# A change to a kernel

A Trainium2 kernel in Tile for eight cores. Each change is traced through the code before it is run; then its result is given, and at the end why.

## The inputs

From the reference program:

~~~python
kernel_name = 'mk_conv_seq_d2_conv_nhwc64_3f072b'
~~~

The reference program's inputs, by name, type and shape, before any split over the cores:

~~~text
x: bfloat16 [2, 256, 64, 64]
L0_conv_w_theta: bfloat16 [128, 256]
L0_conv_b_theta: bfloat16 [128]
L0_conv_w_phi: bfloat16 [128, 256]
L0_conv_b_phi: bfloat16 [128]
L0_conv_w_g: bfloat16 [128, 256]
L0_conv_b_g: bfloat16 [128]
L0_conv_w_out: bfloat16 [256, 128]
L0_conv_b_out: bfloat16 [256]
L1_conv_norm1_g: bfloat16 [256]
L1_conv_norm1_b: bfloat16 [256]
L1_conv_qkv_w: bfloat16 [768, 256]
L1_conv_qkv_b: bfloat16 [768]
L1_conv_rpb_table: bfloat16 [225, 8]
L1_conv_proj_w: bfloat16 [256, 256]
L1_conv_proj_b: bfloat16 [256]
L1_conv_gaze_w: bfloat16 [9, 9, 1, 256]
L1_conv_gaze_b: bfloat16 [256]
L1_conv_norm2_g: bfloat16 [256]
L1_conv_norm2_b: bfloat16 [256]
L1_conv_fc1_w: bfloat16 [1024, 256]
L1_conv_fc1_b: bfloat16 [1024]
L1_conv_fc2_w: bfloat16 [256, 1024]
L1_conv_fc2_b: bfloat16 [256]
~~~

## The kernel

This version passes the check below.

~~~python
import numpy as np
import ml_dtypes
import concourse.bass as bass
from concourse import mybir
from concourse.kernels.custom_comms.mesh import tile_mesh_allgather_device, tile_mesh_alltoall_device
BF = mybir.dt.bfloat16
F32 = mybir.dt.float32
ALU = mybir.AluOpType
AF = mybir.ActivationFunctionType
AX = mybir.AxisListType
GROUPS = [list(range(8))]
UNIT = 904
RATE = 430
SWITCH = 107
LAG = 200
def input_shard_spec():
    return {"L1_conv_gaze_w": (None, None, None, ("core_a", "core_b", "hbm"))}
def _perm_tables():
    ident = np.eye(128, dtype=np.float32)
    J = np.zeros((128, 128), np.float32)
    for par in range(2):
        for x in range(64):
            nx, wx = divmod(x, 8)
            J[par * 64 + 63 - (wx * 8 + nx), par * 64 + x] = 1
    return np.stack([ident, J], axis=1).astype(ml_dtypes.bfloat16)
def kernel(tc, ins, outs):
    nc = tc.nc
    with nc.allow_non_contiguous_dma("layout loads"), nc.allow_low_precision("bf16 compute"):
        _Kernel(tc, ins, outs).run()
class _Kernel:
    def __init__(self, tc, ins, outs):
        self.tc, self.nc, self.ins, self.out = tc, tc.nc, ins, outs[0]
    def run(self):
        tc = self.tc
        from contextlib import ExitStack
        with ExitStack() as st:
            P = lambda **k: st.enter_context(tc.tile_pool(**k))
            self.c1 = P(name="c1", bufs=1)
            self.w2 = P(name="w2", bufs=2)
            self.w4 = P(name="w4", bufs=4)
            self.dr = P(name="dr", bufs=1, space=bass.MemoryType.DRAM)
            self.ps = P(name="ps", bufs=2, space=bass.MemoryType.PSUM)
            self.pa = P(name="pa", bufs=1, space=bass.MemoryType.PSUM)
            self.rr = 0
            self.tail = False
            self.chains = []
            self.credit = 0.0
            self.now = 0.0
            self.clk = {}
            self.banks = [0.0, 0.0]
            self.used = 0
            self.kv = [[], []]
            self.a0 = [None, None]
            self.L = [dict(b=0), dict(b=1)]
            PE, ACT, DVE = mybir.EngineType.PE, mybir.EngineType.Activation, mybir.EngineType.DVE
            self.setup_a()
            self.theta(0)
            for _ in self.proj_chunk(0):
                pass
            with tc.manual_schedule(engines={PE, ACT, DVE}):
                self.body()
    def body(self):
        parts = [(0, 0, 4), (0, 4, 2), (0, 6, 2), (1, 0, 4), (1, 4, 2), (1, 6, 2)]
        ev = {k[:2]: dict(done=False, t=0.0) for k in parts}
        pj = self.chain(self.proj_gen())
        sc = self.chain(self.setup_c(), pj)
        po = self.chain(self.proj_own(), pj)
        th = self.chain(self.theta_gen(1), po)
        s00 = self.chain(self.stage1(0, 0, 4), ev[0, 0], sc)
        sd = self.chain(self.setup_d(), sc, th)
        s04 = self.chain(self.stage1(0, 4, 2), ev[0, 4], sc)
        s06 = self.chain(self.stage1(0, 6, 2, send=0), ev[0, 6], sc, s04)
        a0 = self.chain(self.attn(0), s00, s04, s06)
        c0 = self.chain(self.conv(0), s00, s06)
        p0 = [self.chain(self.proj(0, q), a0, c0, pri=3) for q in range(2)]
        s10 = self.chain(self.stage1(1, 0, 4), ev[1, 0], s06, pri=1)
        s14 = self.chain(self.stage1(1, 4, 2, send=0), ev[1, 4], s10, pri=1)
        im = self.chain(self.start_image(), s14, c0, pri=1)
        s16 = self.chain(self.stage1(1, 6, 2, send=1), ev[1, 6], pri=0)
        m0 = [self.chain(self.mlp_h(0, q), ev[1, 6], p0[q], pri=4) for q in range(2)]
        a1 = self.chain(self.attn(1), s16, s14, *m0, pri=2)
        c1 = self.chain(self.conv(1), s16, im, pri=1)
        for q in range(2):
            self.chain(self.mlp_o(0, q), m0[q], pri=5)
        for q in range(2):
            p = self.chain(self.proj(1, q), a1, c1, pri=0)
            h = self.chain(self.mlp_h(1, q), p, pri=1)
            self.chain(self.mlp_o(1, q), h, pri=2)
        self.stream(parts, ev, {1: [pj], 3: [po, sc, th]})
        self.tail = True
        self.drain()
    def start_image(self):
        yield dict(lat=3000)
        self.image(1, 0)
        yield dict(dve=900)
    def chain(self, gen, *after, pri=0):
        c = dict(gen=gen, after=after, done=False, t=0.0, ready=0.0, last=None, pri=pri)
        self.chains.append(c)
        return c
    def able(self, c):
        return all(d["done"] for d in c["after"])
    def start_time(self, c):
        return max([c["ready"]] + [d["t"] for d in c["after"]])
    def advance(self, c, now):
        self.used = 0
        try:
            cost = c["gen"].send(c["last"])
        except StopIteration:
            c["done"] = True
            self.chains.remove(c)
            return 0
        t = now
        tb = None
        for k, v in cost.items():
            if k == "lat":
                t += v
            elif k == "until":
                pass
            elif k == "bg":
                self.clk["pool"] = max(self.clk.get("pool", 0), t) + v
            else:
                t = max(self.clk.get(k, 0), t) + v
                self.clk[k] = t
                if k != "pe" and tb is None:
                    tb = t
        for _ in range(self.used):
            self.banks.pop(0)
            self.banks.append(tb or t)
        c["t"] = c["last"] = t
        c["ready"] = cost.get("until", t + LAG)
        return cost.get("pe", 0)
    def step(self, rate):
        self.now += UNIT
        self.credit = min(self.credit + rate, 700.0)
        first = True
        while self.credit > 0:
            for c in self.chains:
                if (self.able(c) and self.start_time(c) <= self.now and self.banks[0] <= self.now + 200
                        and self.clk.get("dve", 0) <= self.now + 1200):
                    break
            else:
                return
            if first:
                self.credit -= SWITCH
            first = False
            self.credit -= self.advance(c, self.now)
    def drain(self, only=None):
        while self.chains:
            cs = [c for c in self.chains if self.able(c) and (only is None or c in only)]
            if not cs:
                break
            t = max(min(self.start_time(c) for c in cs), self.clk.get("pe", 0))
            c = min((c for c in cs if self.start_time(c) <= t), key=lambda c: c["pri"])
            self.advance(c, self.start_time(c))
    def bank(self, dtype=F32):
        n = 512 if dtype == F32 else 1024
        self.used += 1
        if not self.tail:
            return self.ps.tile([128, n], dtype, tag="ox", name="ox")
        self.rr += 1
        which = self.rr % 3
        if which == 0:
            return self.ps.tile([128, n], dtype, tag="ox", name="ox")
        if which == 1:
            return self.pa.tile([128, n], dtype, tag="acc%d" % (self.rr // 3 % 2), name="oxa")
        return self.ps.tile([128, n], dtype, tag="S", name="oxs")
    def transposes(self, blocks, evac):
        nc = self.nc
        t = self.bank(BF)
        for i, a in enumerate(blocks):
            nc.tensor.transpose(t[:, i * 128:(i + 1) * 128], a, self.ident)
        evac(t[:, :len(blocks) * 128])
    def setup_a(self):
        nc, ins, c1 = self.nc, self.ins, self.c1
        tab = nc.inline_tensor(_perm_tables(), name="permtab")
        pt = c1.tile([128, 2, 128], BF, name="permt")
        nc.scalar.dma_start(out=pt[:], in_=tab[:, :, :])
        self.ident, self.J = pt[:, 0, :], pt[:, 1, :]
        wn = {}
        for nm in ("theta", "phi", "g"):
            wn[nm] = c1.tile([128, 256], BF, name="wn_" + nm)
            nc.scalar.dma_start(out=wn[nm][:], in_=ins["L0_conv_w_" + nm][:, :])
        self.bbc = {}
        for nm in ("theta", "phi"):
            t = c1.tile([128, 128], BF, name="bbc_" + nm)
            nc.scalar.dma_start(out=t[:], in_=ins["L0_conv_b_" + nm][:].partition_broadcast(128))
            self.bbc[nm] = t
        t = c1.tile([128, 1], BF, name="bg")
        nc.scalar.dma_start(out=t[:], in_=ins["L0_conv_b_g"][:].unsqueeze(1))
        self.load_x()
        self.load_w()
        self.setup_b()
        self.mhalf = c1.tile([128, 4], F32, name="mhalf")
        nc.vector.memset(self.mhalf[:], -0.5)
        self.wT = {}
        for nm in ("theta", "phi", "g"):
            wt = c1.tile([128, 2, 128], BF, name="wt_" + nm)
            self.transposes([wn[nm][:, k * 128:(k + 1) * 128] for k in range(2)],
                            lambda p, wt=wt: nc.vector.tensor_copy(wt[:].rearrange("p a b -> p (a b)"), p))
            self.wT[nm] = wt
        self.bg = c1.tile([128, 1], F32, name="bg32")
        nc.vector.tensor_copy(self.bg[:], t[:])
    def load_x(self):
        nc = self.nc
        pid = nc.sync.partition_id()
        xs = self.ins["x"].rearrange("b (k p) h w -> b p k h w", p=128)
        xt = [self.c1.tile([128, 2, 8, 64], BF, name="xo%d" % b) for b in range(2)]
        for k in range(2):
            nc.sync.dma_start(out=xt[0][:, k], in_=xs[0][:, k, bass.ds(pid * 8, 8), :])
        self.xo = [t[:].rearrange("p k h w -> p k (h w)") for t in xt]
        self.xk = []
        xk = self.c1.tile([128, 8, 2, 512], BF, tag="big", name="xk")
        for q in range(8):
            t = xk[:, q]
            nc.sync.dma_start(out=t, in_=xs[0][:, :, q * 8:(q + 1) * 8, :].rearrange("p k h w -> p k (h w)"))
            self.xk.append(t)
        for k in range(2):
            nc.sync.dma_start(out=xt[1][:, k], in_=xs[1][:, k, bass.ds(pid * 8, 8), :])
    def theta(self, b):
        for _ in self.theta_gen(b):
            pass
    def theta_gen(self, b):
        nc = self.nc
        if b == 0:
            self.thT = []
        thT = self.c1.tile([128, 8, 128], BF, name="thT%d" % b)
        self.thT.append(thT)
        xo = self.xo[b]
        for half in range(2):
            p = self.bank()
            for h in range(4):
                for k in range(2):
                    r = half * 4 + h
                    for d in range(2):
                        nc.tensor.matmul(p[d * 64:d * 64 + 64, h * 128:(h + 1) * 128], xo[:, k, r * 64:(r + 1) * 64],
                                         self.wT["theta"][:, k, :], start=(k == 0), stop=(k == 1))
            nc.vector.tensor_tensor(thT[:, half * 4:half * 4 + 4], p[:].rearrange("p (a c) -> p a c", a=4),
                                    self.bbc["theta"][:].unsqueeze(1).to_broadcast([128, 4, 128]), ALU.add)
            yield dict(pe=430, dve=600)
    def keys_values(self, x, ph, g):
        nc = self.nc
        p = self.bank()
        for i in range(4):
            for k in range(2):
                nc.tensor.matmul(p[:, i * 128:(i + 1) * 128], x[:, k, i * 128:(i + 1) * 128],
                                 self.wT["phi"][:, k, :], start=(k == 0), stop=(k == 1))
        nc.vector.tensor_tensor(ph, p[:].rearrange("p (a c) -> p a c", a=4),
                                self.bbc["phi"][:].unsqueeze(1).to_broadcast([128, 4, 128]), ALU.add)
        yield dict(pe=430, dve=600, until=0)
        p = self.bank()
        for k in range(2):
            nc.tensor.matmul(p[:], self.wT["g"][:, k, :], x[:, k, :], start=(k == 0), stop=(k == 1))
        nc.vector.memset(g[:, :, 64:65], 1.0)
        nc.vector.tensor_scalar(g[:, :, 0:64], p[:].rearrange("p (a c) -> p a c", a=8), self.bg[:], None, ALU.add)
        yield dict(pe=430, dve=680, until=0)
    def proj_chunk(self, q):
        if q == 0:
            self.kv0 = self.c1.tile([128, 8, 1032], BF, tag="kv0", name="kv0")
        kv = self.kv0[:, q]
        ph = kv[:, 0:512].rearrange("p (a c) -> p a c", a=4)
        g = kv[:, 512:1032].rearrange("p (a c) -> p a c", a=8)
        self.kv[0].append((ph, g))
        yield from self.keys_values(self.xk[q], ph, g)
    def proj_gen(self):
        for q in range(1, 8):
            yield from self.proj_chunk(q)
    def proj_own(self):
        own = self.c1.tile([128, 1032], BF, name="kvown")
        yield from self.keys_values(self.xo[1], own[:, 0:512].rearrange("p (a c) -> p a c", a=4),
                                   own[:, 512:1032].rearrange("p (a c) -> p a c", a=8))
        ev = self.c1.tile([128, 8, 1032], BF, tag="big", name="kvall")
        tile_mesh_allgather_device(self.tc, ev[:], own[:], "R p f -> S p R f", replica_groups=GROUPS)
        for q in range(8):
            self.kv[1].append((ev[:, q, 0:512].rearrange("p (a c) -> p a c", a=4),
                               ev[:, q, 512:1032].rearrange("p (a c) -> p a c", a=8)))
    def stream(self, parts, ev, need):
        nc = self.nc
        units = [(p, u) for p in parts for u in range(32 * p[2] // 4)]
        pend = []
        acc = {}
        def av(p, u, P):
            b, r0, nr = p
            npr = 4 // nr
            if u == 0:
                acc[p] = [self.pa.tile([128, nr, 65], F32, tag="acc%d" % r, name="acc") for r in range(2)]
            for pr in range(npr):
                for j in range(2):
                    h = (u * npr + pr) * 2 + j
                    g = self.kv[b][h // 8][1]
                    for nt in range(nr):
                        for r in range(2):
                            nc.tensor.matmul(acc[p][r][:, nt, :], P[r * 64:(r + 1) * 64, j, (pr * nr + nt) * 128:(pr * nr + nt + 1) * 128],
                                             g[r * 64:(r + 1) * 64, h % 8, :], start=(h == 0 and nt == 0),
                                             stop=(h == 63 and nt == nr - 1), skip_group_check=True)
            if u == 8 * nr - 1:
                self.finish_part(p, acc.pop(p), ev[p[:2]])
        for n, (p, u) in enumerate(units):
            b, r0, nr = p
            npr = 4 // nr
            if u == 0:
                if need.get(parts.index(p)):
                    self.drain(need[parts.index(p)])
                if r0 == 0:
                    self.a0[b] = self.c1.tile([128, 8, 65], F32, name="a0_%d" % b)
                    self.L[b]["oT"] = self.c1.tile([128, 8, 64], BF, name="oT%d" % b)
            S = self.ps.tile([128, 2, 512], F32, tag="S", name="S")
            for pr in range(npr):
                for r in range(2):
                    h = (u * npr + pr) * 2 + r
                    ph = self.kv[b][h // 8][0]
                    nc.tensor.matmul(S[:, r, pr * nr * 128:(pr + 1) * nr * 128], ph[r * 64:(r + 1) * 64, (h % 8) // 2, :],
                                     self.thT[b][r * 64:(r + 1) * 64, r0:r0 + nr].rearrange("p a c -> p (a c)"), start=True, stop=True)
            P = self.w4.tile([128, 2, 512], BF, name="P")
            nc.scalar.activation(P[:].rearrange("p a c -> p (a c)"), S[:].rearrange("p a c -> p (a c)"), AF.Exp)
            pend.append((p, u, P))
            if len(pend) > 2:
                av(*pend.pop(0))
            if not any(q == 8 * o[2] - 1 for o, q, _ in pend[:2]) or n == len(units) - 1:
                self.step(RATE)
            else:
                self.now += UNIT
                self.credit += RATE
        for it in pend:
            av(*it)
    def finish_part(self, p, acc, event):
        nc = self.nc
        b, r0, nr = p
        rs = slice(r0, r0 + nr)
        a0 = self.a0[b]
        nc.vector.tensor_copy(a0[:, rs], acc[0][:])
        nc.vector.tensor_tensor(a0[:, rs], a0[:, rs], acc[1][:], ALU.add)
        rl = self.w2.tile([128, 4, 1], F32, name="rl")
        nc.vector.reciprocal(rl[:, 0:nr], a0[:, rs, 64:65])
        nc.vector.tensor_tensor(self.L[b]["oT"][:, rs, :], a0[:, rs, 0:64], rl[:, 0:nr].to_broadcast([128, nr, 64]), ALU.mult)
        event["done"] = True
        event["t"] = self.clk["dve"] = max(self.clk.get("dve", 0), self.now) + 1100
    def col(self, name, n):
        t = self.c1.tile([128, n], BF, name="cb_" + name)
        self.nc.sync.dma_start(out=t[:], in_=self.ins[name][:].rearrange("(k p) -> p k", p=128))
        return t
    def bcast(self, name, off, n):
        t = self.c1.tile([128, n], BF, name="bc_" + name)
        self.nc.sync.dma_start(out=t[:], in_=self.ins[name][off:off + n].partition_broadcast(128))
        return t
    def setup_b(self):
        nc, ins, c1 = self.nc, self.ins, self.c1
        dma = nc.sync.dma_start
        self.kbd = [c1.tile([128, 2, 8, 4, 64], BF, name="kbd%d" % b) for b in range(2)]
        self.hmask = c1.tile([128, 4], F32, name="hmask")
        nc.vector.memset(self.hmask[:], 0.0)
        for hh in range(4):
            nc.vector.memset(self.hmask[hh * 32:hh * 32 + 32, hh:hh + 1], 1.0)
        self.kbm = c1.tile([128, 2, 4], F32, name="kbm")
        self.vbd = c1.tile([128, 8, 4, 64], BF, name="vbd")
        nc.gpsimd.memset(self.vbd[:], 0.0)
        self.img = c1.tile([128, 72, 32], BF, name="img")
        nc.gpsimd.memset(self.img[:], 0.0)
        wz = c1.tile([32, 10, 128], BF, name="wz")
        nc.gpsimd.memset(wz[:], 0.0)
        gw = ins["L1_conv_gaze_w"]
        for dy in range(9):
            dma(out=wz[:, dy, 59:68], in_=gw[dy, :, 0, :].rearrange("w c -> c w"))
        wd = self.dr.tile([32, 10, 128], BF, name="wd")
        dma(out=wd[:], in_=wz[:])
        self.TW = c1.tile([128, 160, 64], BF, name="TW")
        wda = wd[:]
        for a in range(2):
            src = bass.AP(wda.tensor, wda.offset + a * 128, [[1, 64], [256, 160], [1, 64]])
            dma(out=self.TW[a * 64:(a + 1) * 64], in_=src)
        tb = c1.tile([8, 225], BF, name="tb")
        dma(out=tb[:], in_=ins["L1_conv_rpb_table"].rearrange("i h -> h i"))
        td = self.dr.tile([8, 225], BF, name="td")
        dma(out=td[:], in_=tb[:])
        bm = c1.tile([128, 8, 64], BF, name="bm")
        tda = td[:]
        te = self.dr.tile([8, 120, 8], BF, name="te")
        dma(out=te[:], in_=bass.AP(tda.tensor, tda.offset, [[1, 8], [15, 120], [1, 8]]))
        tea = te[:]
        for wp in range(2):
            for ny in range(8):
                src = bass.AP(tea.tensor, tea.offset + ny * 8, [[960, 8], [120, 8], [1, 64]])
                dma(out=bm[wp * 64 + ny * 8: wp * 64 + ny * 8 + 8], in_=src)
        self.biasT = c1.tile([128, 8, 64], BF, name="biasT")
        nc.gpsimd.tensor_copy(self.biasT[:], bm[:, :, ::-1])
    def load_w(self):
        nc, ins, c1 = self.nc, self.ins, self.c1
        dma = nc.sync.dma_start
        self.wo = c1.tile([128, 2, 128], BF, tag="hT0", name="wo_n")
        dma(out=self.wo[:], in_=ins["L0_conv_w_out"].rearrange("(k p) c -> p k c", p=128))
        self.qn = c1.tile([128, 6, 256], BF, tag="PT", name="qkv_n")
        dma(out=self.qn[:], in_=ins["L1_conv_qkv_w"].rearrange("(k p) c -> p k c", p=128))
        self.pn = c1.tile([128, 2, 256], BF, tag="x2b0", name="proj_n")
        dma(out=self.pn[:], in_=ins["L1_conv_proj_w"].rearrange("(k p) c -> p k c", p=128))
        self.f1 = c1.tile([128, 8, 256], BF, tag="x1_1", name="fc1_n")
        dma(out=self.f1[:], in_=ins["L1_conv_fc1_w"].rearrange("(k p) c -> p k c", p=128))
        self.f2 = c1.tile([128, 2, 1024], BF, tag="vs2", name="fc2_n")
        dma(out=self.f2[:], in_=ins["L1_conv_fc2_w"].rearrange("(k p) c -> p k c", p=128))
        self.bo = self.bcast("L0_conv_b_out", 0, 256)
        self.pb = c1.tile([1, 256], BF, name="pb")
        dma(out=self.pb[:], in_=ins["L1_conv_proj_b"][:].unsqueeze(0))
        self.ones = c1.tile([1, 128], BF, name="ones")
        nc.vector.memset(self.ones[:], 1.0)
        self.vb = self.bcast("L1_conv_qkv_b", 512, 256)
        self.cols = {n: self.col(n, k) for n, k in (("L1_conv_norm1_g", 2), ("L1_conv_norm1_b", 2), ("L1_conv_norm2_g", 2),
                                                    ("L1_conv_norm2_b", 2), ("L1_conv_qkv_b", 6), ("L1_conv_gaze_b", 2),
                                                    ("L1_conv_fc1_b", 8), ("L1_conv_fc2_b", 2))}
    def setup_c(self):
        nc, c1 = self.nc, self.c1
        tr = lambda n: dict(pe=54 * n, dve=60 + 65 * n)
        self.woT = c1.tile([128, 256], BF, name="woT")
        self.transposes([self.wo[:, k, :] for k in range(2)], lambda p: nc.vector.tensor_copy(self.woT[:], p))
        yield tr(2)
        self.qkvT = c1.tile([128, 2, 768], BF, name="qkvT")
        for k in range(2):
            self.transposes([self.qn[:, o, k * 128:(k + 1) * 128] for o in range(6)],
                            lambda p, k=k: nc.vector.tensor_copy(self.qkvT[:, k, :], p))
            yield tr(6)
        f = {}
        for n, t in self.cols.items():
            f[n] = c1.tile(list(t.shape), F32, name="cf_" + n)
            nc.vector.tensor_copy(f[n][:], t[:])
        self.g1, self.b1, self.g2, self.b2 = (f["L1_conv_norm%d_%s" % (i, c)] for i in (1, 2) for c in "gb")
        self.qkvb = f["L1_conv_qkv_b"]
        for ch in range(2):
            nc.vector.tensor_scalar(self.kbm[:, ch], self.hmask[:], self.qkvb[:, 2 + ch:3 + ch], None, ALU.mult)
        self.ab = c1.tile([128, 2], F32, name="ab")
        nc.vector.tensor_tensor(self.ab[:], f["L1_conv_gaze_b"][:], self.qkvb[:, 4:6], ALU.add)
        self.f1b, self.f2b = f["L1_conv_fc1_b"], f["L1_conv_fc2_b"]
        yield dict(dve=800)
    def setup_d(self):
        nc, c1 = self.nc, self.c1
        tr = lambda n: dict(pe=54 * n, dve=60 + 65 * n)
        self.projT = c1.tile([128, 2, 256], BF, name="projT")
        self.projTp = c1.tile([128, 2, 256], BF, name="projTp")
        for k in range(2):
            self.transposes([self.pn[:, o, k * 128:(k + 1) * 128] for o in range(2)],
                            lambda p, k=k: nc.vector.tensor_copy(self.projT[:, k, :], p))
            yield tr(2)
            self.transposes([self.pn[:, o, k::2] for o in range(2)],
                            lambda p, k=k: nc.vector.tensor_copy(self.projTp[:, k, :], p))
            yield tr(2)
        self.fc1T = c1.tile([128, 2, 1024], BF, name="fc1T")
        for k in range(2):
            self.transposes([self.f1[:, o, k * 128:(k + 1) * 128] for o in range(8)],
                            lambda p, k=k: nc.vector.tensor_copy(self.fc1T[:, k, :], p))
            yield tr(8)
        self.fc2T = c1.tile([128, 8, 256], BF, name="fc2T")
        for o in range(2):
            self.transposes([self.f2[:, o, k * 128:(k + 1) * 128] for k in range(8)],
                            lambda p, o=o: nc.vector.tensor_copy(self.fc2T[:, :, o * 128:(o + 1) * 128],
                                                                 p.rearrange("p (k c) -> p k c", k=8)))
            yield tr(8)
    def rstd(self, mv, n):
        nc = self.nc
        rs = self.w4.tile([128, 2], F32, name="rs")
        ve = self.w4.tile([128, 2], F32, name="ve")
        nc.vector.tensor_scalar(ve[:, 0:n], mv[:, 0:n, 1], 1e-5, None, ALU.add)
        nc.gpsimd.tensor_tensor(rs[:, 0:n], ve[:, 0:n], self.mhalf[:, 0:n], ALU.pow)
        return rs
    def ln_stats(self, xin):
        nc = self.nc
        n = xin.shape[1]
        st = self.w4.tile([128, 2, 6], F32, name="st")
        mv = self.w4.tile([128, 2, 2], F32, name="mv")
        for t in range(n):
            nc.vector.bn_stats(st[:, t, :], xin[:, t, :])
        for t in range(n):
            nc.vector.bn_aggr(mv[:, t, :], st[:, t, :])
        return mv, self.rstd(mv, n)
    def ln_apply(self, xin, mv, rs):
        nc = self.nc
        n = xin.shape[1]
        xn = self.w4.tile([128, 2, 256], BF, name="xn")
        for t in range(n):
            nc.vector.tensor_scalar(xn[:, t, :], xin[:, t, :], mv[:, t, 0:1], rs[:, t:t + 1], ALU.subtract, ALU.mult)
        return xn
    def channels_psum(self, xn, n):
        nc = self.nc
        p = self.bank(BF)
        for k in range(2):
            for t in range(n):
                nc.tensor.transpose(p[:, (k * n + t) * 128:(k * n + t + 1) * 128], xn[:, t, k * 128:(k + 1) * 128], self.ident)
        return p
    def l1_alloc(self, b):
        c1, L = self.c1, self.L[b]
        L["x1"] = c1.tile([128, 4, 256], F32, tag="x1_%d" % b, name="x1")
        L["xT"] = c1.tile([128, 2, 8, 64], BF, name="xT_%d" % b)
        L["xW"] = c1.tile([128, 2, 8, 8, 8], BF, name="xW_%d" % b)
        L["qT"] = c1.tile([128, 2, 8, 8, 8], BF, name="qT_%d" % b)
        if b == 0:
            L["vs"] = [(0, c1.tile([128, 8, 8, 32], BF, tag="vs0", name="vs"))]
        else:
            L["vs"] = [(0, c1.tile([128, 8, 6, 32], BF, tag="vs2", name="vs")),
                       (6, c1.tile([128, 8, 2, 32], BF, tag="vs1", name="vs"))]
        L["vr"] = {}
    def stage1(self, b, r0, nr, send=None):
        nc, L = self.nc, self.L[b]
        if "xT" not in L:
            self.l1_alloc(b)
        xo, oT, xT, xW, qT = self.xo[b], L["oT"][:].rearrange("p a c -> p (a c)"), L["xT"], L["xW"], L["qT"]
        t0, n = r0 // 2, nr // 2
        rows = slice(r0, r0 + nr)
        p = self.bank()
        for i in range(n):
            sl = slice((t0 + i) * 128, (t0 + i + 1) * 128)
            nc.tensor.matmul(p[:, i * 256:(i + 1) * 256], oT[:, sl], self.woT[:], start=True, stop=False, skip_group_check=True)
            for k in range(2):
                nc.tensor.matmul(p[:, i * 256 + k * 128:i * 256 + (k + 1) * 128], xo[:, k, sl], self.ident,
                                 start=False, stop=(k == 1), skip_group_check=True)
        x1 = L["x1"][:, t0:t0 + n]
        nc.vector.tensor_tensor(x1, p[:, 0:n * 256].rearrange("p (a c) -> p a c", a=n),
                                self.bo[:].unsqueeze(1).to_broadcast([128, n, 256]), ALU.add)
        mv, rs = self.ln_stats(x1)
        yield dict(pe=214 * n, dve=170 + 640 * n, pool=500)
        xn = self.ln_apply(x1, mv, rs)
        yield dict(dve=330 * n)
        p = self.channels_psum(xn, n)
        for k in range(2):
            nc.vector.tensor_scalar(xT[:, k, rows].rearrange("p r (w n) -> p r n w", w=8),
                                    p[:, k * n * 128:(k + 1) * n * 128].rearrange("p (r n w) -> p r n w", r=nr, n=8),
                                    self.g1[:, k:k + 1], self.b1[:, k:k + 1], ALU.mult, ALU.add)
        yield dict(pe=108 * n, dve=120 + 270 * n)
        for rp in range(r0, r0 + nr, 2):
            p = self.bank()
            for i in range(2):
                for k in range(2):
                    for d in range(2):
                        nc.tensor.matmul(p[d * 64:d * 64 + 64, i * 256:(i + 1) * 256], xT[:, k, rp + i, :],
                                         self.qkvT[:, k, 512:768], start=(k == 0), stop=(k == 1))
            off, vs = [v for v in L["vs"] if v[0] <= rp][-1]
            nc.vector.tensor_tensor(vs[:, :, rp - off:rp - off + 2, :].rearrange("p j r c -> p r j c"),
                                    p[:].rearrange("p (r j c) -> p r j c", r=2, j=8),
                                    self.vb[:].rearrange("p (j c) -> p j c", j=8).unsqueeze(1).to_broadcast([128, 2, 8, 32]), ALU.add)
            if rp == r0:
                for k in range(2):
                    nc.gpsimd.tensor_copy(xW[:, k, :, rows, :].rearrange("p n r w -> p r w n"),
                                          xT[:, k, rows].rearrange("p r (w n) -> p r w n", w=8))
            yield dict(pe=430, dve=600, bg=1130 * n if rp == r0 else 0, until=0)
        if send is not None:
            self.exchange_v(b, send)
        c = nr * 64
        for ch in range(2):
            p = self.bank()
            for k in range(2):
                nc.tensor.matmul(p[:, 0:c], self.qkvT[:, k, 256 + ch * 128:256 + (ch + 1) * 128], xT[:, k, rows].rearrange("p r x -> p (r x)"),
                                 start=(k == 0), stop=(k == 1))
            pv = p[:, 0:c].rearrange("p (r w n) -> p r w n", r=nr, w=8)
            kb = self.kbd[b][:, ch].rearrange("p n h (r w) -> p h r w n", r=8)
            for hh in range(4):
                if self.tail and hh % 2:
                    nc.scalar.activation(kb[:, hh, rows], pv, AF.Identity, scale=self.hmask[:, hh:hh + 1], bias=self.kbm[:, ch, hh:hh + 1])
                else:
                    nc.vector.tensor_scalar(kb[:, hh, rows], pv, self.qkvb[:, 2 + ch:3 + ch], self.hmask[:, hh:hh + 1], ALU.add, ALU.mult)
            yield dict(pe=c, dve=240 + 4 * c if not self.tail else 120 + 2 * c, until=0)
            p = self.bank()
            for k in range(2):
                nc.tensor.matmul(p[:, 0:c], self.qkvT[:, k, ch * 128:(ch + 1) * 128], xT[:, k, rows].rearrange("p r x -> p (r x)"),
                                 start=(k == 0), stop=(k == 1))
            nc.vector.tensor_scalar(qT[:, ch, :, rows, :].rearrange("p n r w -> p r w n"),
                                    p[:, 0:c].rearrange("p (r w n) -> p r w n", r=nr, w=8),
                                    self.qkvb[:, ch:ch + 1], 4.0, ALU.add, ALU.mult)
            yield dict(pe=c, dve=60 + c, until=0)
    def exchange_v(self, b, i):
        L = self.L[b]
        off, vs = L["vs"][i]
        nr = vs.shape[2]
        vr = self.c1.tile([128, 8, nr * 32], BF, tag="vr%d" % i, name="vr")
        tile_mesh_alltoall_device(self.tc, vr[:], vs[:].rearrange("p j r c -> p j (r c)"), replica_groups=GROUPS, stream="v")
        L["vr"][i] = (off, nr, vr)
    def image(self, b, i):
        nc = self.nc
        off, nr, vr = self.L[b]["vr"][i]
        v = vr[:].rearrange("p y (r c) -> p r y c", r=nr)
        f0 = 4 + off * 8
        nc.vector.tensor_copy(self.img[0:64, f0:f0 + nr * 8, :].rearrange("p (r y) c -> p r y c", r=nr), v[0:64])
        nc.vector.tensor_copy(self.img[64:128, f0 - 1:f0 - 1 + nr * 8, :].rearrange("p (r y) c -> p r y c", r=nr), v[64:128])
    def conv(self, b):
        nc, c1, L = self.nc, self.c1, self.L[b]
        gs = c1.tile([128, 8, 16, 8], BF, name="gs")
        yield dict(lat=3500)
        for i in range(len(L["vs"])):
            if not (b == 1 and i == 0):
                self.image(b, i)
        yield dict(dve=1100 if b == 0 else 300)
        for q in range(2):
            p = self.bank()
            for cp in range(8):
                for d in range(5):
                    for par in range(2):
                        c = (q * 8 + cp) * 2 + par
                        nc.tensor.matmul(p[par * 64:par * 64 + 64, cp * 64:(cp + 1) * 64], self.TW[:, c * 5 + d, :],
                                         self.img[:, 2 * d:2 * d + 64, c], start=(d == 0), stop=(d == 4), skip_group_check=True)
                if cp in (1, 3, 5):
                    yield dict(pe=540, until=0)
            nc.vector.tensor_copy(gs[:, :, q * 8:q * 8 + 8, :].rearrange("p y c r -> p c r y"),
                                  p[:].rearrange("p (c r y) -> p c r y", c=8, r=8))
            yield dict(pe=540, dve=600)
        gr = c1.tile([128, 8, 128], BF, name="gr")
        tile_mesh_alltoall_device(self.tc, gr[:], gs[:].rearrange("p y c r -> p y (c r)"), replica_groups=GROUPS, stream="g")
        yield dict(lat=3500)
        gzT = c1.tile([128, 2, 8, 64], BF, name="gzT")
        L["gzT"] = gzT
        grv = gr[:].rearrange("p j (c r) -> p r (j c)", r=8)
        p = self.bank(BF)
        for r in range(8):
            nc.tensor.transpose(p[:, r * 128:(r + 1) * 128], grv[:, r, :], self.J)
        nc.vector.tensor_copy(gzT[:].rearrange("p a r x -> p r a x"), p[:].rearrange("p (r a x) -> p r a x", r=8, a=2))
        yield dict(pe=432, dve=1100)
    def attn_v(self, b, wp):
        nc, xW = self.nc, self.L[b]["xW"]
        p = self.bank()
        for i in range(2):
            w = wp * 2 + i
            for k in range(2):
                for d in range(2):
                    nc.tensor.matmul(p[d * 64:d * 64 + 64, i * 256:(i + 1) * 256], xW[:, k, w].rearrange("p r x -> p (r x)"),
                                     self.qkvT[:, k, 512:768], start=(k == 0), stop=(k == 1))
        for par in range(2):
            s = slice(par * 64, par * 64 + 64)
            o = self.vbd[s, wp * 2:wp * 2 + 2, :, par * 32:par * 32 + 32]
            i = p[s].rearrange("p (w h a d) -> p w h a d", w=2, h=4, a=2)[:, :, :, par, :]
            if self.tail:
                nc.scalar.activation(o, i, AF.Identity)
            else:
                nc.vector.tensor_copy(o, i)
    def attn_s(self, b, wp):
        nc, qT = self.nc, self.L[b]["qT"][:].rearrange("p c n r w -> p c (n r w)")
        p = self.bank()
        nc.tensor.matmul(p[:], self.ident, self.biasT[:].rearrange("p h m -> p (h m)"), start=True, stop=False, skip_group_check=True)
        for i in range(2):
            w = wp * 2 + i
            for ch in range(2):
                nc.tensor.matmul(p[i * 64:(i + 1) * 64, ch * 256:(ch + 1) * 256], qT[:, ch, w * 64:(w + 1) * 64],
                                 self.kbd[b][:, ch, w].rearrange("p h m -> p (h m)"), start=False, stop=True, skip_group_check=True)
        p3 = p[:].rearrange("p (h m) -> p h m", h=8)
        mx = self.w4.tile([128, 8, 1], F32, name="mx")
        nc.vector.tensor_reduce(mx[:], p3, AX.X, ALU.max)
        sb = self.w2.tile([128, 8, 64], F32, name="sb")
        nc.vector.tensor_tensor(sb[:], p3, mx[:].to_broadcast([128, 8, 64]), ALU.subtract)
        return sb
    def attn_e(self, sb):
        nc = self.nc
        pe = self.w2.tile([128, 8, 64], BF, name="pe")
        self.last_exp = nc.scalar.activation(pe[:], sb[:], AF.Exp)
        return pe
    def attn_n(self, pe):
        nc = self.nc
        l = self.w4.tile([128, 8, 1], F32, name="l")
        nc.vector.tensor_reduce(l[:], pe[:], AX.X, ALU.add)
        rl = self.w4.tile([128, 8, 1], F32, name="rlw")
        nc.vector.reciprocal(rl[:], l[:])
        pn = self.w4.tile([128, 8, 64], BF, name="pn")
        nc.gpsimd.tensor_tensor(pn[:], pe[:], rl[:].to_broadcast([128, 8, 64]), ALU.mult)
        return pn
    def attn_t(self, PT, pns, wp):
        nc = self.nc
        pt = self.bank(BF)
        for j in range(2):
            for hp in range(4):
                o = j * 512 + hp * 128
                nc.tensor.transpose(pt[:, o:o + 128], pns[wp + j][:, hp * 2:hp * 2 + 2, :].rearrange("p h m -> p (h m)"), self.ident)
        o = PT[:, wp:wp + 2].rearrange("p a h n -> p (a h n)")
        if self.tail:
            nc.scalar.activation(o, pt[:], AF.Identity)
        else:
            nc.vector.tensor_copy(o, pt[:])
    def attn(self, b):
        nc, c1, L = self.nc, self.c1, self.L[b]
        PT = c1.tile([128, 4, 4, 128], BF, name="PT")
        sb, pe, pn, ts, te, tn = {}, {}, {}, {}, {}, {}
        for i in range(6):
            if i < 4:
                sb[i] = self.attn_s(b, i)
                ts[i] = yield dict(pe=430, dve=1200, until=ts.get(i - 1, 0))
            if 0 <= i - 1 < 4:
                pe[i - 1] = self.attn_e(sb[i - 1])
                te[i - 1] = yield dict(act=480, until=0)
            if i < 4:
                self.attn_v(b, i)
                yield dict(pe=430, **{"act" if self.tail else "dve": 800}, until=te.get(i - 2, 0))
            else:
                yield dict(until=te[i - 2])
            if 0 <= i - 2 < 4:
                pn[i - 2] = self.attn_n(pe[i - 2])
                tn[i - 2] = yield dict(dve=700, pool=1100, until=tn.get(1, 0) if i == 4 else ts.get(i, 0))
            if i == 4:
                self.attn_t(PT, pn, 0)
                yield dict(pe=432, **{"act" if self.tail else "dve": 1100}, until=te[3])
        yield dict(until=tn[3])
        self.attn_t(PT, pn, 2)
        yield dict(pe=432, **{"act" if self.tail else "dve": 1100})
        aT = c1.tile([128, 2, 512], BF, name="aT")
        L["aT"] = aT
        for ch in range(2):
            p = self.bank()
            for w in range(8):
                for e in range(2):
                    hp = ch * 2 + e
                    o = p[e * 64:e * 64 + 64, :].rearrange("p (y n x) -> p n y x", y=8, n=8)[:, w]
                    nc.tensor.matmul(o, self.vbd[:, w, hp, :], PT[:, w // 2, hp, (w % 2) * 64:(w % 2) * 64 + 64],
                                     start=(w == 0), stop=(w == 7), skip_group_check=True)
            if self.tail:
                nc.scalar.activation(aT[:, ch, :], p[:], AF.Identity, bias=self.ab[:, ch:ch + 1])
            else:
                nc.vector.tensor_scalar(aT[:, ch, :], p[:], self.ab[:, ch:ch + 1], None, ALU.add)
            yield dict(pe=216, **{"act" if self.tail else "dve": 600}, until=0)
        yield {}
    def proj(self, b, tp):
        nc, L = self.nc, self.L[b]
        if "hT" not in L:
            L["hT"] = self.c1.tile([128, 2, 512], BF, name="hT%d" % b)
            L["x2b"] = self.c1.tile([128, 4, 256], BF, name="x2b%d" % b)
        hT, x2b = L["hT"], L["x2b"]
        p = self.bank()
        for i in range(2):
            t = tp * 2 + i
            o = p[:, i * 256:(i + 1) * 256]
            for k in range(2):
                nc.tensor.matmul(o, L["aT"][:, k, t * 128:(t + 1) * 128], self.projT[:, k, :], start=(k == 0), stop=False)
            nc.tensor.matmul(o, self.ones[:], self.pb[:], start=False, stop=False)
            for k in range(2):
                nc.tensor.matmul(o, L["gzT"][:, k, 2 * t:2 * t + 2, :].rearrange("p r x -> p (r x)"), self.projTp[:, k, :], start=False, stop=(k == 1))
            if i == 0:
                yield dict(pe=535, until=0)
        x2 = self.w2.tile([128, 2, 256], F32, name="x2")
        nc.vector.tensor_tensor(x2[:], p[:].rearrange("p (a c) -> p a c", a=2), L["x1"][:, tp * 2:tp * 2 + 2, :], ALU.add)
        mv, rs = self.ln_stats(x2[:])
        nc.gpsimd.tensor_copy(x2b[:, tp * 2:tp * 2 + 2], x2[:])
        yield dict(pe=535, dve=1450, pool=600)
        hn = self.ln_apply(x2[:], mv, rs)
        yield dict(dve=660)
        p = self.channels_psum(hn, 2)
        for k in range(2):
            nc.vector.tensor_scalar(hT[:, k, tp * 256:(tp + 1) * 256], p[:, k * 256:(k + 1) * 256], self.g2[:, k:k + 1], self.b2[:, k:k + 1],
                                    ALU.mult, ALU.add)
        yield dict(pe=216, dve=660)
    def mlp_h(self, b, tp):
        nc, c1, L = self.nc, self.c1, self.L[b]
        sl = slice(tp * 256, (tp + 1) * 256)
        if not hasattr(self, "G"):
            self.G = c1.tile([128, 2, 2, 8, 256], BF, tag="kv0", name="G")
        G = self.G[:, b, tp]
        for o in range(0, 8, 2):
            p = self.bank()
            for e in range(2):
                for k in range(2):
                    nc.tensor.matmul(p[:, e * 256:(e + 1) * 256], self.fc1T[:, k, (o + e) * 128:(o + e + 1) * 128], L["hT"][:, k, sl],
                                     start=(k == 0), stop=(k == 1))
            for e in range(2):
                nc.scalar.activation(G[:, o + e, :], p[:, e * 256:(e + 1) * 256], AF.Gelu, bias=self.f1b[:, o + e:o + e + 1])
            yield dict(pe=430, act=720, until=0)
    def mlp_o(self, b, tp):
        nc, c1, L = self.nc, self.c1, self.L[b]
        G = self.G[:, b, tp]
        y = c1.tile([128, 2, 256], BF, tag="y%d" % tp, name="y")
        for ch in range(2):
            p = self.bank()
            for t in range(2):
                nc.tensor.matmul(p[:, t * 128:(t + 1) * 128], L["x2b"][:, tp * 2 + t, ch * 128:(ch + 1) * 128], self.ident,
                                 start=(t == 0), stop=False, skip_group_check=True)
            for o in range(8):
                nc.tensor.matmul(p[:, 0:256], self.fc2T[:, o, ch * 128:(ch + 1) * 128], G[:, o, :],
                                 start=False, stop=(o == 7), skip_group_check=True)
                if o == 3:
                    yield dict(pe=535, until=0)
            nc.vector.tensor_scalar(y[:, ch, :], p[:, 0:256], self.f2b[:, ch:ch + 1], None, ALU.add)
            yield dict(pe=430, dve=340, until=0)
        if "ev" not in L:
            L["ev"] = c1.tile([128, 2, 8, 512], BF, tag="big", name="ev")
        ev = L["ev"][:, tp]
        tile_mesh_allgather_device(self.tc, ev, y[:].rearrange("p a b -> p (a b)"), "R p f -> S p R f", replica_groups=GROUPS, stream="y")
        for ch in range(2):
            dst = self.out[b, ch * 128:(ch + 1) * 128].rearrange("c (r t h) w -> c t r (h w)", t=2, h=4)[:, tp]
            nc.sync.dma_start(out=dst, in_=ev[:, :, ch * 256:(ch + 1) * 256])
~~~

## The check

Each version is built for the chip and then run in the instruction-level simulator with its race detector on. The run must end, and the outputs must be finite and agree with the reference within bounds. A version can fail by a data race, a semaphore race, a deadlock, NaN or inf, wrong values, a read of memory that it has not written, or a refusal by the build. The simulator fills memory that was never written with NaN and refuses most reads of bytes that still belong to an earlier tile. Tile gives a tile its slot at its first write; tiles of one tag take their slots in the order in which the code first writes them, while other ready work may be reordered; a deadlock over slots is found when the kernel is built. The race detector takes semaphore waits and drains, with what follows from them, as order. Queue order serves between TensorE's matmuls and transposes, except in the row-tile case below; on another engine it does not order a compute instruction's write after an earlier compute instruction's read, whatever the distance. It also counts as data races, when nothing orders them, two engines on one PSUM bank and 32-partition quadrant, reads included; two matmuls from different row tiles of one tiling mode into one bank and quadrant; and two Pool instructions in which different Q7 cores both read or both write the same 16 partitions, the cores being counted from each operand's start partition. A wait on an engine's compute instruction covers its earlier compute instructions. Most reads of SBUF or PSUM bytes last written under another tensor's name are refused, padding included.

## Change 1, to the kernel above

~~~diff
--- before.py
+++ after.py
@@ -13,6 +13,8 @@
 RATE = 430
 SWITCH = 107
 LAG = 200
+WAIT = 4
+LO, HI = 1e-30, 1e30
 def input_shard_spec():
     return {"L1_conv_gaze_w": (None, None, None, ("core_a", "core_b", "hbm"))}
 def _perm_tables():
@@ -50,6 +52,7 @@
             self.banks = [0.0, 0.0]
             self.used = 0
             self.kv = [[], []]
+            self.kvt = [None, None]
             self.a0 = [None, None]
             self.L = [dict(b=0), dict(b=1)]
             PE, ACT, DVE = mybir.EngineType.PE, mybir.EngineType.Activation, mybir.EngineType.DVE
@@ -256,6 +259,7 @@
     def proj_chunk(self, q):
         if q == 0:
             self.kv0 = self.c1.tile([128, 8, 1032], BF, tag="kv0", name="kv0")
+            self.kvt[0] = self.kv0
         kv = self.kv0[:, q]
         ph = kv[:, 0:512].rearrange("p (a c) -> p a c", a=4)
         g = kv[:, 512:1032].rearrange("p (a c) -> p a c", a=8)
@@ -269,6 +273,7 @@
         yield from self.keys_values(self.xo[1], own[:, 0:512].rearrange("p (a c) -> p a c", a=4),
                                    own[:, 512:1032].rearrange("p (a c) -> p a c", a=8))
         ev = self.c1.tile([128, 8, 1032], BF, tag="big", name="kvall")
+        self.kvt[1] = ev
         tile_mesh_allgather_device(self.tc, ev[:], own[:], "R p f -> S p R f", replica_groups=GROUPS)
         for q in range(8):
             self.kv[1].append((ev[:, q, 0:512].rearrange("p (a c) -> p a c", a=4),
@@ -278,6 +283,14 @@
         units = [(p, u) for p in parts for u in range(32 * p[2] // 4)]
         pend = []
         acc = {}
+        todo = []
+        def settle(wait):
+            for it in list(todo):
+                it[0] -= 1
+                if it[0] <= 0 or not wait:
+                    todo.remove(it)
+                    self.guard(*it[1:])
+                    self.normalise(it[1], ev[it[1][:2]])
         def av(p, u, P):
             b, r0, nr = p
             npr = 4 // nr
@@ -293,7 +306,7 @@
                                              g[r * 64:(r + 1) * 64, h % 8, :], start=(h == 0 and nt == 0),
                                              stop=(h == 63 and nt == nr - 1), skip_group_check=True)
             if u == 8 * nr - 1:
-                self.finish_part(p, acc.pop(p), ev[p[:2]])
+                todo.append([WAIT, p, self.finish_part(p, acc.pop(p))])
         for n, (p, u) in enumerate(units):
             b, r0, nr = p
             npr = 4 // nr
@@ -315,6 +328,7 @@
             pend.append((p, u, P))
             if len(pend) > 2:
                 av(*pend.pop(0))
+            settle(True)
             if not any(q == 8 * o[2] - 1 for o, q, _ in pend[:2]) or n == len(units) - 1:
                 self.step(RATE)
             else:
@@ -322,16 +336,75 @@
                 self.credit += RATE
         for it in pend:
             av(*it)
-    def finish_part(self, p, acc, event):
+        settle(False)
+    def finish_part(self, p, acc):
         nc = self.nc
         b, r0, nr = p
         rs = slice(r0, r0 + nr)
         a0 = self.a0[b]
         nc.vector.tensor_copy(a0[:, rs], acc[0][:])
         nc.vector.tensor_tensor(a0[:, rs], a0[:, rs], acc[1][:], ALU.add)
+        ok = self.w2.tile([128, 2, 4], BF, name="ok")
+        nc.vector.tensor_scalar(ok[:, 0, 0:nr], a0[:, rs, 64], LO, None, ALU.is_ge)
+        nc.vector.tensor_scalar(ok[:, 1, 0:nr], a0[:, rs, 64], HI, None, ALU.is_le)
+        t = self.bank()
+        for i in range(2):
+            nc.tensor.matmul(t[0:1, 0:nr], self.onec[:], ok[:, i, 0:nr], start=(i == 0), stop=(i == 1))
+        flag = self.c1.tile([1, 1], mybir.dt.int32, name="flag%d%d" % p[:2])
+        cnt = self.w2.tile([1, 1], F32, name="cnt")
+        nc.vector.tensor_reduce(cnt[:], t[0:1, 0:nr], AX.X, ALU.add)
+        nc.vector.tensor_copy(flag[:], cnt[:])
+        return flag
+    def guard(self, p, flag):
+        tc, nc, c1 = self.tc, self.nc, self.c1
+        b, r0, nr = p
+        kv = self.kvt[b]
+        val = nc.values_load(flag[0:1, 0:1], min_val=0, max_val=256 * nr)
+        with tc.If(val < 256 * nr):
+            thr = c1.tile([128, 128], BF, tag="gthr", name="thr")
+            m = c1.tile([128, 1], F32, tag="gm", name="m")
+            mt = c1.tile([128, 1], F32, tag="gmt", name="mt")
+            s = c1.tile([128, 65], F32, tag="gs65", name="s65")
+            P = c1.tile([128, 8, 128], BF, tag="gP", name="gP")
+            PT = c1.tile([128, 8, 128], BF, tag="gPT", name="gPT")
+            kc = c1.tile([128, 1032], BF, tag="gkc", name="kc")
+            def scores(q):
+                nc.vector.tensor_copy(kc[:], kv[:, bass.ds(q, 1), :].rearrange("p a c -> p (a c)"))
+                S = self.ps.tile([128, 2, 512], F32, tag="S", name="S")
+                for r in range(2):
+                    nc.tensor.matmul(S[:, r, :], thr[r * 64:(r + 1) * 64, :],
+                                     kc[r * 64:(r + 1) * 64, 0:512], start=True, stop=True)
+                return S[:].rearrange("p a c -> p (a c)")
+            with tc.For_i(0, nr) as i:
+                nc.vector.tensor_copy(thr[:], self.thT[b][:, bass.ds(r0 + i, 1), :].rearrange("p a c -> p (a c)"))
+                nc.vector.memset(m[:], -3.0e38)
+                nc.vector.memset(s[:], 0.0)
+                with tc.For_i(0, 8) as q:
+                    S = scores(q)
+                    nc.vector.tensor_reduce(mt[:], S, AX.X, ALU.max)
+                    nc.vector.tensor_tensor(m[:], m[:], mt[:], ALU.max)
+                nc.vector.tensor_scalar(m[:], m[:], -1.0, None, ALU.mult)
+                with tc.For_i(0, 8) as q:
+                    S = scores(q)
+                    nc.scalar.activation(P[:].rearrange("p a c -> p (a c)"), S, AF.Exp, bias=m[:])
+                    t = self.ps.tile([128, 8, 128], BF, tag="ox", name="ox")
+                    for k in range(8):
+                        nc.tensor.transpose(t[:, k, :], P[:, k, :], self.ident)
+                    nc.vector.tensor_copy(PT[:], t[:])
+                    o = self.ps.tile([128, 65], F32, tag="ox", name="ox")
+                    for k in range(8):
+                        h = (k % 4) * 2 + k // 4
+                        nc.tensor.matmul(o[:], PT[:, k, :], kc[:, 512 + h * 65:577 + h * 65],
+                                         start=(k == 0), stop=(k == 7))
+                    nc.vector.tensor_tensor(s[:], s[:], o[:], ALU.add)
+                nc.vector.tensor_copy(self.a0[b][:, bass.ds(r0 + i, 1), :].rearrange("p a c -> p (a c)"), s[:])
+    def normalise(self, p, event):
+        nc = self.nc
+        b, r0, nr = p
+        rs = slice(r0, r0 + nr)
         rl = self.w2.tile([128, 4, 1], F32, name="rl")
-        nc.vector.reciprocal(rl[:, 0:nr], a0[:, rs, 64:65])
-        nc.vector.tensor_tensor(self.L[b]["oT"][:, rs, :], a0[:, rs, 0:64], rl[:, 0:nr].to_broadcast([128, nr, 64]), ALU.mult)
+        nc.vector.reciprocal(rl[:, 0:nr], self.a0[b][:, rs, 64:65])
+        nc.vector.tensor_tensor(self.L[b]["oT"][:, rs, :], self.a0[b][:, rs, 0:64], rl[:, 0:nr].to_broadcast([128, nr, 64]), ALU.mult)
         event["done"] = True
         event["t"] = self.clk["dve"] = max(self.clk.get("dve", 0), self.now) + 1100
     def col(self, name, n):
@@ -398,6 +471,8 @@
         self.bo = self.bcast("L0_conv_b_out", 0, 256)
         self.pb = c1.tile([1, 256], BF, name="pb")
         dma(out=self.pb[:], in_=ins["L1_conv_proj_b"][:].unsqueeze(0))
+        self.onec = c1.tile([128, 1], BF, name="onec")
+        nc.vector.memset(self.onec[:], 1.0)
         self.ones = c1.tile([1, 128], BF, name="ones")
         nc.vector.memset(self.ones[:], 1.0)
         self.vb = self.bcast("L1_conv_qkv_b", 512, 256)
~~~

### Trace

1. The hunks in order.
 - New constants `WAIT`, `LO`, `HI`.
 - `self.kvt` keeps the whole key/value tiles: `kv0` for image 0, `kvall` for image 1.
 - `stream` gains `todo` and `settle`. The end of a part now appends `[WAIT, p, flag]`, and `settle(True)` follows each unit's `av`. `settle(False)` follows the final `av` calls.
 - `finish_part` keeps the two accumulator reads and adds `ok` (w2), one `ox` bank, `cnt` (w2) and `flagXY` (c1, one per part).
 - `guard` adds `values_load`, `tc.If`, nested `For_i`, seven c1 tags, and tiles of PSUM tags `S` and `ox`.
 - `normalise` takes over the reciprocal, the product into `oT`, and the event.
 - `load_w` adds `onec`, [128,1] bf16, set to 1.0 on VectorE.

2. Countdown. For part (0,0,4), `u == 31` is the last unit. Its `av` appends count 4, and the same iteration's `settle(True)` leaves 3. Three iterations later the count is 0, so `guard` and `normalise` run. The middle parts behave alike. Could the last part never settle? The loop ends with two items in `pend`; the `for it in pend` loop calls `av`, which appends (1,6,2), and `settle(False)` takes it whatever its count. The event of (1,6) is then set before `self.drain()`. The only drains inside the stream name `pj`, `po`, `sc` and `th`, none of which needs an event. No chain is stranded.

3. Flag arithmetic. `ok[:, 0]` and `ok[:, 1]` hold 1.0 where the sum is at least 1e-30 and at most 1e30. Two matmuls with `onec` as the stationary operand accumulate into `t[0:1, 0:nr]`, `start` on the first and `stop` on the second, so each column becomes 2·128 = 256. The reduce gives 256·nr, which is 1024 for nr=4 and 512 for nr=2. These are exact in fp32, and the int32 copy holds the same number. `max_val=256 * nr` admits it. With ordinary sums `val < 256 * nr` is false and the body is skipped. The previous version divided by the same sums and agreed with the reference, so sums far outside the bounds are not expected.

4. Legality of the flag path. The matmul operands are bf16 in SBUF and its output is fp32 in one bank; VectorE reads PSUM and writes SBUF. Who writes `onec`? `nc.vector.memset(self.onec[:], 1.0)` in `load_w`, under its own name, before the body. `ok[:, i, 0:nr]` reads exactly the columns that the two compares wrote. `cnt` and `flag` are written whole.

5. PSUM slots. `ox` has two banks, `S` two tiles of two banks, and `acc0` and `acc1` one each: eight, as before. Could the new `t`, or the guard's `t` and `o`, wait for a bank that is held open across the If? Chains that yield with an open bank are `conv`, `proj` and `mlp_o`. During the stream `conv(0)` may hold one. `p0` chains wait for `c0` to be done, so conv and proj do not overlap. Can both proj chains be open together? `proj(0,0)` yields with `until=0` and stands earlier in `self.chains`, so each `step` picks it before `proj(0,1)`. Thus at most one bank is held. The guard's `t` is finished by `tensor_copy(PT[:], t[:])` before `o` is first written, so one free bank suffices, given allocation from the free pool. `S` tiles of earlier units have their Exp already issued. The slots close.

6. Accumulators. The next part's `acc` is first written after `finish_part` has issued both reads of the old one, so the release needs only VectorE work that depends on earlier matmuls. The flag matmul waits on VectorE, which waits on nothing later in PE order. No cycle appears.

7. Lifetime of `kv0` and `kvall`. `G` takes tag `kv0` in `mlp_h(0)`, which follows `ev[1, 6]`; every guard of image 0 has been issued by then. Tag `big` passes from `kvall` to the output `ev` in `mlp_o`, after all guards of image 1. The guards read complete tiles: `pj` and `po` are drained before parts 1 and 3, ahead of the corresponding guards.

8. Guard body, as built. `thr[r*64:...]` with `kc[r*64:..., 0:512]` writes `S[:, r, :]`, one bank per row tile, so different row tiles do not share a bank. The transposes fill 8·128 bf16 = 2048 bytes, and `o` takes 65 fp32. Head index h = (k % 4)·2 + k // 4 gives 0,2,4,6,1,3,5,7, matching the order of `S`. `kc` columns end at 577+7·65 = 1032. `m`, `s`, `thr` and `kc` are each written before they are read in a trip. Dynamic slices touch only the free dimension. If taken, the row is replaced by a max-shifted sum, which `normalise` divides in the usual way.

9. Space, per partition with 32-byte padding.
 - c1 before: tables, weights and biases of setup_a 4192; `xo` 4096; `big` 16512; `thT` 4096; `kv0` 16512; `kvown` 2080; `a0` 4160; `oT` 2048; `kbd` 16384; masks 64; `vbd` 4096; `img` 4608; `wz` 2560; `TW` 20480; `tb` 480; `bm` and `biasT` 2048; `hT` 4096; `PT` 4096; `x2b` 4096; `x1` 8192; `vs` 9216; `bo`, `pb`, `ones`, `vb` 1792; columns 256; setup_c 3872; setup_d 10240; `xT`, `xW`, `qT` 12288; `vr` 5120; `gs`, `gr`, `gzT` 6144; `aT` 2048; `y` 2048. Sum 177920.
 - w2: 5152·2 = 10304. w4: 4352·4 = 17408. Total 205632.
 - New: 256+32+32+288+2048+2048+2080 = 6784; flags 192; `onec` 32; `ok` and `cnt` 128. Sum 7136.
 The total is 212768 against about 208 KiB, the usable size that the Trainium skill's SBUF page gives. It fits, but with almost nothing spare. Any allocation hidden in a helper is not printed.

10. Ordering through the If. The flag's producer is VectorE, and the loads depend on that tile. `a0` is written inside the block and read by `normalise` afterwards, tracked by Tile. The old bodies of the reciprocal and product are unchanged apart from their position. Events, except the last part's, move three units later, which only delays chains.

11. Weighing. No printed line yields a race, a wrong sum or a slot cycle. The riskiest new access is the dynamic read of `kv` and write of `a0` under the If; Tile's dependences and the later event close it. The remaining exposure is the build: the few spare bytes, and If with nested loops inside the manual schedule. A pass is forecast, with a refusal as the chief alternative.

Verdict before the run: it passes the check (chance of passing: 64 in 100).

### Result

The version deadlocked.

~~~text
concourse.bass_interp.DeadlockException: Deadlock detected!
Tile ev_4965 (needed by I-4968, InstRemoteDMABroadcastHostgenTriggerAnt from custom_comms/mesh.py::135) is waiting for a slot of tag 'big' of pool 'c1' (bufs=1); all of that tag's slots are held by kvall_904.
Tile ox_3574 (needed by I-3515, BassTileConditionalBlock from kernel.py::363) is waiting for a slot of tag 'ox' (without tag= or offset=, a tile's tag is its name) of pool 'ps' (bufs=2); only 1 of that tag's slots is held (by ox_3414), but this control-flow block can't start until as many are free as its body uses.
If the tiles on a line above must be live at the same time, raise bufs= for their tag or give some of them another tag.
Core 0, ins I-3596, InstReciprocal from kernel.py::406 deadlocked waiting for instruction I-3594, InstTensorCopy from kernel.py::400 to complete in instruction I-3596
Core 0, ins I-3596, InstReciprocal from kernel.py::406 deadlocked waiting for instruction I-3515, BassTileConditionalBlock from kernel.py::363 to start in instruction I-3596
Core 0, ins I-3597, InstTensorTensor from kernel.py::407 deadlocked waiting for instruction I-3594, InstTensorCopy from kernel.py::400 to complete in instruction I-3597
Core 0, ins I-3597, InstTensorTensor from kernel.py::407 deadlocked waiting for instruction I-3596, InstReciprocal from kernel.py::406 to complete in instruction I-3597
Core 0, ins I-3598, InstMatmult from kernel.py::666 deadlocked waiting for instruction I-3515, BassTileConditionalBlock from kernel.py::363 to start in instruction I-3598
Core 0, ins I-3599, InstMatmult from kernel.py::666 deadlocked waiting for instruction I-3598, InstMatmult from kernel.py::666 to start in instruction I-3599
Core 0, ins I-3600, InstMatmult from kernel.py::666 deadlocked waiting for instruction I-3599, InstMatmult from kernel.py::666 to start in instruction I-3600
Core 0, ins I-3601, InstMatmult from kernel.py::666 deadlocked waiti
~~~

## Trying a fix

The message says that the conditional block I-3515, from `guard`, needs more `ox` slots than are free: one of two is held, by ox_3414. Its body writes two `ox` tiles, `t` and `o`, and the block starts only when both slots are free. Step 5 counted reuse inside the block and let one free bank suffice. `conv` and `proj` yield with a bank open, so the holder is likely one of these. Its remaining matmuls are issued after the If and cannot start before it, as the waits of I-3598 onward fit. kvall_904 holding `big` likely only follows; the message is cut. The line at fault is the `ox` tile for `o`. A repair can let the block run with one `ox` slot. `S` is dead once Exp has made `P`, so its first 65 columns can hold `o` without another slot or more PSUM.

~~~diff
--- before.py
+++ after.py
@@ -392,10 +392,10 @@
                         nc.tensor.transpose(t[:, k, :], P[:, k, :], self.ident)
                     nc.vector.tensor_copy(PT[:], t[:])
-                    o = self.ps.tile([128, 65], F32, tag="ox", name="ox")
+                    o = S[:, 0:65]
                     for k in range(8):
                         h = (k % 4) * 2 + k // 4
-                        nc.tensor.matmul(o[:], PT[:, k, :], kc[:, 512 + h * 65:577 + h * 65],
+                        nc.tensor.matmul(o, PT[:, k, :], kc[:, 512 + h * 65:577 + h * 65],
                                          start=(k == 0), stop=(k == 7))
-                    nc.vector.tensor_tensor(s[:], s[:], o[:], ALU.add)
+                    nc.vector.tensor_tensor(s[:], s[:], o, ALU.add)
                 nc.vector.tensor_copy(self.a0[b][:, bass.ds(r0 + i, 1), :].rearrange("p a c -> p (a c)"), s[:])
     def normalise(self, p, event):
~~~

The body now needs one `ox` slot, and the stream leaves at most one bank open, so the block can start. No `S` tile stays open across a guard, since each Exp is issued first. The 65 fp32 columns lie in one bank of `S` and are written after Exp has read it. PSUM and SBUF totals do not grow. The chief risk is a second fault behind the deadlock, in the nested loops or in another slot held across the If. Chance of passing: 73 in 100.

The patched version passed the check.

The run confirms that one `ox` slot lets the block start; the patched version was not run on a chip. The patch cures the fault for the check and gives up only a separate bank for `o`. It still relies on at most one chain holding a bank open at a guard. With ordinary sums the branch is skipped, so the pass likely does not test the body's arithmetic. The try left the holder open between `conv` and `proj`. Counted in the failing version, line 666 is the `self.TW` matmul, which points to `conv(0)`.

## Why change 1 failed

A Tile `If` schedules everything inside it as one discrete unit, so the slots of its body must be free before it starts. Earlier work can still free one while the block waits, but here the release of ox_3414 needs matmuls emitted after the block, and the messages show those waiting for the block to start. Before the change no conditional block stood between the yields of `conv`. Its open bank blocked nobody for good, because the other users of `ox` took the second bank and returned it.

On a chip. The build stops while the instructions are being ordered, so no program exists and nothing reaches a chip.

The trace in hindsight. Step 5 went wrong. It found that `conv(0)` may hold a bank, then closed with "so one free bank suffices, given allocation from the free pool". That treated the If body as ordinary code whose tiles take slots one after another. The printed yields, the two `ox` tiles of the body and `bufs=2` were enough to raise the conflict.

Step 7 placed `mlp_o`'s `ev` after all guards of image 1, which is right for the code order but says nothing of a guard that never starts. Step 11 repeated the error of step 5 in saying that no printed line yields a slot cycle. It named the dynamic accesses as the riskiest, and the spare bytes and the If with nested loops as the remaining exposure, without counting the block's slots.

No second fault showed. The patched version keeps the If, the nested loops, the flag path and the SBUF tiles that step 9 counted, and it was built, so the worries about space and about nested loops in the manual schedule did not materialise.

To carry over. When a conditional block is inserted into a manually ordered stream, count the slots its whole body takes of each tag, and check that they are free even while a suspended generator holds one whose release is emitted after the block.
